# Graph transformer layer with edge-biased attention after an on-chip edge sort

A Trainium2 kernel in raw Bass, and a series of changes to it. Each change is traced through the code, then its result is given.

The first phase sorts the edges by source row. TensorE counts one-hot bins in PSUM, and the Vector `step` turns them into one target position per edge in `pos_i`. The Activation `fill` packs eight biases and the destination into `rec_w`, and Pool scatters each record to `records`, with four steps per tile of 128 rows and the QKV projections interleaved. The second phase gathers records, queries and key/value rows and runs a running-maximum softmax, the output projection, the later norms and the MLP. `region_c` is laid out twice, once for each phase, and semaphore counts order the queues: `pos_ready` and `rec_ready` release a scatter, and `SCAT` tells when its buffers are free again.

## The inputs

The reference program's inputs, by name, type and shape:

~~~text
x: float32 [4096, 512]
src: int32 [131072]
dst: int32 [131072]
edge_attr_8: float32 [131072, 8]
L0_gnn_Wq: float32 [512, 512]
L0_gnn_bq: float32 [512]
L0_gnn_Wk: float32 [512, 512]
L0_gnn_bk: float32 [512]
L0_gnn_Wv: float32 [512, 512]
L0_gnn_bv: float32 [512]
L0_gnn_Wo: float32 [512, 512]
L0_gnn_bo: float32 [512]
L0_gnn_ln1_g: float32 [512]
L0_gnn_ln1_b: float32 [512]
L0_gnn_ln2_g: float32 [512]
L0_gnn_ln2_b: float32 [512]
L0_gnn_W1: float32 [512, 1024]
L0_gnn_b1: float32 [1024]
L0_gnn_W2: float32 [1024, 512]
L0_gnn_b2: float32 [512]
~~~

## The kernel

This version passes the check below. Parts that the changes do not touch are left out, as marked.

~~~python
from contextlib import ExitStack
import concourse.bass as bass
from concourse import mybir
F32 = mybir.dt.float32
BF16 = mybir.dt.bfloat16
I32 = mybir.dt.int32
I16 = mybir.dt.int16
ALU = mybir.AluOpType
ACT = mybir.ActivationFunctionType
AX = mybir.AxisListType
P = 128
HEADS = 8
GROUP = 8
SUB = GROUP // 2
STREAMS = 8
SIDE = STREAMS // 2
REC = 12
LO = 64
EPS = 1e-5
PAIRS = GROUP // 2
PEEL = 5
RING = 3
FRONT = PEEL * GROUP
PAD_BIAS = -3.0e38
FLOOR = -1.0e38
TINY = 1.0e-30
RESET_AT = 240
SEED = float(0x5F3759DF - (1 << 31))
WHOLE = 12582912.0
NO_COL = 1 << 20
def layer_kernel(nc, x, src, dst, edge_bias, Wq, bq, Wk, bk, Wv, bv, Wo, bo, ln1_g, ln1_b,
                 ln2_g, ln2_b, W1, b1, W2, b2, out):
    L, C = x.shape
    E = src.shape[0]
    HID = W1.shape[1]
    D = C // HEADS
    NT = L // P
    KT = C // P
    HT = HID // P
    HI = L // LO
    COLS = E // P
    STEPS = COLS // STREAMS
    SPI = STEPS // NT
    TB = COLS // P
    RPP = L // P
    NAREA = (E // GROUP + 6 * L) // PEEL
    NBLK = NAREA * PEEL
    SH = SUB * HEADS
    FOLD = P // SH
    PADN = 80
    SCALE = float(D) ** -0.5
# ... lines 52 to 55 left out
    srcT = nc.dram_tensor("srcT", [COLS, P], I16, kind="Internal").ap()
    hiT = nc.dram_tensor("hiT", [COLS, P], I16, kind="Internal").ap()
    records = nc.dram_tensor("records", [NBLK * GROUP, REC], F32, kind="Internal").ap()
    row_info = nc.dram_tensor("row_info", [L, 4], F32, kind="Internal").ap()
    row_key = nc.dram_tensor("row_key", [L], F32, kind="Internal").ap()
    bias_rows = nc.dram_tensor("bias_rows", [3, 3 * C], BF16, kind="Internal").ap()
    q_rows = nc.dram_tensor("q_rows", [L, C], F32, kind="Internal").ap()
    x_rows = nc.dram_tensor("x_rows", [L, 2 * C], F32, kind="Internal").ap()
    kv = nc.dram_tensor("kv", [L, 2 * C], F32, kind="Internal").ap()
    blocks = records.rearrange("(n g) r -> n (g r)", g=GROUP)
    areas = records.rearrange("(n g) r -> n (g r)", g=FRONT)
    with ExitStack() as ctx:
        def sb(name, shape, dt=F32):
            return ctx.enter_context(nc.sbuf_tensor(name, shape, dt))
        def sem(name):
            return ctx.enter_context(nc.semaphore(name))
        HALF = GROUP * 2 * C
        region_a = sb("region_a", [P, RING * HALF])
        KV = [region_a[:, r * HALF:(r + 1) * HALF].rearrange("p (s c) -> p s c", s=GROUP) for r in range(RING)]
        pos_a = [0]
        def early(words):
            v = region_a[:, pos_a[0]:pos_a[0] + words]
            pos_a[0] += words
            return v
        edge_sb = early(COLS * HEADS)
        src_f, hi_f = (early(COLS) for _ in range(2))
        hi_b, lo_b = (early(COLS // 2).bitcast(BF16) for _ in range(2))
        int_a, int_b, dst_i = (early(COLS).bitcast(I32) for _ in range(3))
        x_in = early(C)
        srcb = [early(STREAMS * P // 2).bitcast(I16) for _ in range(2)]
# ... lines 86 to 96 left out
        REGION_C = 17536
        region_c = sb("region_c", [P, REGION_C])
        pos_c = [0]
        def part(words):
            v = region_c[:, pos_c[0]:pos_c[0] + words]
            pos_c[0] += words
            return v
# ... lines 104 to 107 left out
        greater = part(L // 2).bitcast(BF16)
        pad_rec = part(PADN * REC).rearrange("p (k r) -> p k r", k=PADN)
        hist_f = part(SIDE * LO)
        hist = part(STREAMS * LO)[0:HI, :].rearrange("h (s l) -> h s l", s=STREAMS)
# ... lines 112 to 116 left out
        hi_oh = [part(STREAMS * HI // 2).bitcast(BF16).rearrange("p (l s) -> p l s", s=STREAMS) for _ in range(2)]
        lo_oh = [part(STREAMS * LO // 2).bitcast(BF16).rearrange("p (l s) -> p l s", s=STREAMS) for _ in range(2)]
        bins = part(STREAMS * LO // 2).bitcast(BF16).rearrange("p (l s) -> p l s", s=STREAMS)
        zeros_bf = part(STREAMS * LO // 2).bitcast(BF16)
        tri, triT, shifted = part(P), part(P), part(P)
        iota_i = part(P).bitcast(I32)
        deg, width, cum, blk, ones_lo, rid_f, key_w = (part(LO)[0:HI, :] for _ in range(7))
        deg_i, nb_i, rid_i = (part(LO)[0:HI, :].bitcast(I32) for _ in range(3))
        info_w = part(4 * LO)[0:HI, :].rearrange("h (l w) -> h l w", w=4)
        iota_f = part(P)
        key_col = part(RPP)
        rank_f, rank_t, rank_p = part(1), part(1), part(1)
        place_oh, tile_info = part(P), part(NT * 4).rearrange("p (t w) -> p t w", w=4)
        widest = part(NT)
        info_sb = part(RPP * 4).rearrange("p (j w) -> p j w", w=4)
        rec_w = [part(STREAMS * REC).rearrange("p (s r) -> p s r", s=STREAMS) for _ in range(SPI)]
        rank_w, base_w = part(STREAMS), part(STREAMS)
        used_sort = pos_c[0]
        pos_c[0] = 0
        row_q = part(2 * C)
        rec_all = part(4 * FRONT * REC).rearrange("p (s r) -> p s r", r=REC)
        x_w = part(2 * C)
        turned_in, turned_out = part(C), part(C)
        att, z2n = turned_in, turned_in
        attT, z2T = turned_out, part(C)
        s_all, z2 = part(2 * C), part(C)
        hT = part(HID)
        prods = part(GROUP * C).rearrange("p (s c) -> p s c", s=GROUP)
        vw = part(GROUP * C).rearrange("p (s c) -> p s c", s=GROUP)
        scT_sb, vT_sb = part(2 * P), part(C)
        assert max(used_sort, pos_c[0]) <= REGION_C
        pos_i = [sb(f"pos_i{i}", [P, STREAMS], I32) for i in range(SPI)]
        part_i = sb("part_i", [P, 1], I32)
        part_f = sb("part_f", [P, 1])
        side_i = sb("side_i", [P, 1], I32)
        side_f = sb("side_f", [P, 1])
        ones_bf = sb("ones_bf", [3, P], BF16)
        ident = sb("ident", [P, P])
        fold = sb("fold", [P, SH])
        quarter_f = sb("quarter_f", [P, 1])
        quarter_i = sb("quarter_i", [P, 1], I32)
        eps_t = sb("eps_t", [P, 1])
        offs = sb("offs", [HI, 1])
        ng_f = sb("ng_f", [NT, 1])
        ng_i = sb("ng_i", [NT, 1], I32)
        counts = sb("counts", [1, NT + 1], I32)[:, :]
        ln1_cols = sb("ln1_cols", [P, 2, KT])
        ln2_cols = sb("ln2_cols", [P, 2, KT])
# ... lines 165 to 175 left out
        row_l = sb("row_l", [P, 4])
        row_x = sb("row_x", [P, 1], I32)
        page = sb("page", [P, 1])
        past = sb("past", [P, 1])
        area_i = sb("area_i", [P, 1], I32)
        cols = [sb(f"cols{r}", [P, GROUP], I32) for r in range(RING)]
        out_idx = sb("out_idx", [P, 1], I32)
        sc = sb("sc", [P, GROUP + 1, HEADS])
        pr = sb("pr", [P, GROUP + 2, HEADS])
        m_run = sb("m_run", [P, HEADS])
        l_run = sb("l_run", [P, HEADS])
        l_inv = sb("l_inv", [P, HEADS])
        singles = [ctx.enter_context(nc.psum_tensor(f"bank{i}", [P, 512], F32)) for i in range(4)]
        wide_ps = [ctx.enter_context(nc.psum_tensor(f"wide{b}", [P, 2, 512], F32)) for b in range(2)]
        bank = [singles[0], wide_ps[1][:, 0, :], singles[1], singles[2], singles[3], wide_ps[0][:, 0, :], wide_ps[0][:, 1, :], wide_ps[1][:, 1, :]]
        hist_ps = bank[3][0:HI, :]
        count_ps = bank[0][:, 0:SIDE * LO]
        turn_ps = bank[2]
        rows_ps = bank[0][:, SIDE * LO:SIDE * LO + NT * 4]
        qkv_ps = [bank[3], bank[4], bank[3]]
        scT_ps, sc_ps = bank[0][:, 0:2 * P], bank[0][:, 2 * P:2 * P + 2 * SH]
        vT_ps, acc_ps = bank[1], bank[7]
        wo_ps, y_ps = bank[3], bank[4]
        h_ps = bank[5:7]
        names = """kv00 kv01 kv02 kv03 kv10 kv11 kv12 kv13 kv20 kv21 kv22 kv23 more_loaded rec_loaded src_loaded edges_loaded weights_loaded consts_a pad_ready
            table_cleared bias_cut bias_out bias_in hist_in hist_turned keys_ready turned turned_sb turned_out onehots_free onehots_ready hist_done prefix_in
            prefix_out info_ready info_out keys_loaded srcb0 srcb1 srcb_used hit_ready g_done sel_free oh1_ready
            counted1 table_ready pos_ready rec_ready scat0 scat1 scat2 scat3 x_loaded stats1 std1 z1_ready z1_turned z1_sb x_out
            qkv_done qkv_sb qkv_out place_ready placed rows_ready ng_turned ng_ready ng_out phase1_dve phase1_act
            phase1_pe weights2 q_loaded xb_ready xb_loaded cols_ready cols_free row_ready prods_a prods_b scT_ready
            scT_sb_ready sc_summed sc_ready p_ready v_pair0 v_pair1 v_pair2 v_pair3 summed0 summed1 summed2 summed3 landed0 landed1 landed2 landed3 vT_sb_ready acc_ready acc_taken
            att_ready att_turned
            att_sb wo_done z2_ready z2_turned z2_sb h_done0 h_done1 h_act0 h_act1 h_ready0 h_ready1 y_done y_taken out_ready out_sent consts_c
            s_ready quiet restarted pool_held dve_held sp_held""".split()
        S = {n: sem(n) for n in names}
        SRCB = [S["srcb0"], S["srcb1"]]
        SCAT = [S[f"scat{j}"] for j in range(SPI)]
        DMA_COUNTS = [S[f"kv{r}{pair}"] for r in range(RING) for pair in range(PAIRS)] + [S["more_loaded"]]
        H_ACT, H_READY = [S["h_act0"], S["h_act1"]], [S["h_ready0"], S["h_ready1"]]
        H_DONE = [S["h_done0"], S["h_done1"]]
        LANDED = [S[f"landed{pair}"] for pair in range(PAIRS)]
        V_READY = [S[f"v_pair{pair}"] for pair in range(PAIRS)]
        SUMMED = [S[f"summed{pair}"] for pair in range(PAIRS)]
        PRODS = [S["prods_a"], S["prods_b"]]
        KVS = [[S[f"kv{h}{pair}"] for pair in range(PAIRS)] for h in range(RING)]
        block = ctx.enter_context(nc.Block())
        def load_count(eng, t):
            return eng.value_load(counts[0:1, bass.ds(t, 1)], min_val=3, max_val=NBLK)
        def count_after(eng, t):
            return load_count(eng, eng.snap(nc.s_assert_within(t + 1, 1, NT, skip_runtime_bounds_check_because="t is a tile")))
        def tiles(eng):
            if eng.engine == mybir.EngineType.PE:
                return nc.Fori(0, NT, engines=[eng.engine], hint_back_edge=True)
            return nc.Fori(0, NT, engines=[eng.engine], head_slot={eng.engine: 0})
        def further(eng, n, body):
            with eng.If(n > 3):
                with nc.Fori(3, n, engines=[eng.engine], head_slot={eng.engine: 0} if eng.engine == mybir.EngineType.PE else None) as i:
                    body(i)
            eng.nop()
        @block.sync
        def _(sp):
# ... lines 237 to 239 left out
            sp.wait_ge(S["pad_ready"], 3)
            flat = records.rearrange("(n p k) r -> n p (k r)", p=P, k=PADN)
            for n in range(flat.shape[0]):
                sp.dma_start(flat[n], pad_rec[:, :, :].rearrange("p k r -> p (k r)")).then_inc(S["table_cleared"], 16)
# ... lines 244 to 275 left out
            def load_chunks(st, b):
                sp.wait_ge(S["srcb_used"], st + 1)
                sp.dma_start(srcb[b], chunk[bass.ds(st, 1), :].broadcast_to([P, STREAMS * P])).then_inc(SRCB[b], 16)
                for side in range(2):
                    of = slice(side * SIDE * P, (side + 1) * SIDE * P)
                    sp.dma_start(hib[b][side * HI:(side + 1) * HI, :], chunk_hi[bass.ds(st, 1), of].broadcast_to([HI, SIDE * P])).then_inc(SRCB[b], 16)
            sp.dma_start(x_in, x[0:P, :]).then_inc(S["x_loaded"], 16)
            for b in range(2):
                load_chunks(b, b)
            with tiles(sp) as it:
                sp.wait_ge(S["xb_ready"], it + 1)
                sp.dma_start(x_rows[bass.ts(it, P), :], xb_row).then_inc(S["x_out"], 16)
                for j in range(2, SPI):
                    load_chunks(it * SPI + j, j % 2)
                with sp.If(it < NT - 1):
                    nxt = nc.s_assert_within(it + 1, 1, NT - 1, skip_runtime_bounds_check_because="the If has it < NT - 1")
                    nxt = sp.snap(nxt)
                    sp.wait_ge(S["z1_ready"], it + 1)
                    sp.dma_start(x_in, x[bass.ts(nxt, P), :]).then_inc(S["x_loaded"], 16)
                    for b in range(2):
                        load_chunks(nxt * SPI + b, b)
# ... lines 297 to 339 left out
                        with sp.Else():
                            arrived(2)
                    with sp.If(sp.snap(i) == 1):
                        sp.reg_mov(coming, count_after(sp, t))
        @block.gpsimd
        def _(pool):
            def hold(semaphore, value):
                pool.wait_ge(semaphore, value)
                pool.sem_inc(S["pool_held"], 1)
            pool.iota(iota_i[:, :], pattern=[[1, P]], base=0, channel_multiplier=0).then_inc(S["consts_a"], 1)
            pool.iota(part_i[:, :], pattern=[[0, 1]], base=0, channel_multiplier=1).then_inc(S["consts_a"], 1)
            pool.iota(rid_i[:, :], pattern=[[1, LO]], base=0, channel_multiplier=LO).then_inc(S["consts_a"], 1)
            pool.memset(pad_rec[:, :, 0:HEADS], PAD_BIAS).then_inc(S["pad_ready"], 1)
            pool.memset(pad_rec[:, :, HEADS:HEADS + 1].bitcast(I32), NO_COL).then_inc(S["pad_ready"], 1)
            pool.memset(pad_rec[:, :, HEADS + 1:REC], 0.0).then_inc(S["pad_ready"], 1)
            for w in rec_w:
                pool.memset(w[:, :, HEADS + 1:REC], 0.0).then_inc(S["consts_c"], 1)
            pool.memset(region_a[:, used_early:], 0.0).then_inc(S["consts_c"], 1)
            pool.wait_ge(S["consts_c"], SPI + 1)
            pool.wait_ge(S["table_cleared"], 16 * (NBLK * GROUP // (P * PADN)))
            with tiles(pool) as it:
                for j in range(SPI):
                    hold(S["pos_ready"], it * SPI + j + 1)
                    hold(S["rec_ready"], it * SPI + j + 1)
                    for s in range(STREAMS):
                        pool.indirect_dma_start(records, bass.IndirectOffsetOnAxis(ap=pos_i[j][:, s:s + 1], axis=0),
                                                rec_w[j][:, s, :], None).then_inc(SCAT[j], 16)
            for j in range(SPI):
                pool.wait_ge(SCAT[j], 16 * STREAMS * NT)
            pool.wait_ge(S["qkv_out"], 32 * NT)
            pool.wait_ge(S["x_out"], 16 * NT)
            pool.wait_ge(S["phase1_dve"], 1)
            pool.wait_ge(S["phase1_act"], 1)
            pool.wait_ge(S["ng_out"], 16)
            pool.wait_ge(S["phase1_pe"], 1)
            pool.wait_ge(S["rows_ready"], 1)
            names = "groups now ring side off page_left late pages since n_resets n_late n_row n_sent n_x count ahead left".split()
            groups, now, ring, side, off, page_left, late, pages, since, n_resets, n_late, n_row, n_sent, n_x, count, ahead, left = (
                pool.alloc_register(f"pool_{name}") for name in names)
            for r in (groups, ring, side, off, late, pages, since, n_resets, n_late, n_row, n_sent, n_x, ahead):
                pool.reg_mov(r, 0)
            pool.reg_mov(now, 1)
            def take_rows(to, of):
                pool.tensor_copy(to, of).then_inc(S["row_ready"], 1)
                pool.reg_add(n_row, n_row, 1)
                hold(S["row_ready"], pool.snap(n_row))
            def load_tile(u):
                pool.indirect_dma_start(rec_all[:, u * FRONT:(u + 1) * FRONT, :].rearrange("p s r -> p (s r)"), None, areas,
                                        bass.IndirectOffsetOnAxis(ap=row_w[:, 1:2].bitcast(I32), axis=0)).then_inc(S["rec_loaded"], 16)
                pool.indirect_dma_start(row_q[:, u * C:(u + 1) * C], None, q_rows,
                                        bass.IndirectOffsetOnAxis(ap=row_w[:, 0:1].bitcast(I32), axis=0)).then_inc(S["q_loaded"], 16)
            def load_x(u):
                take_rows(row_x[:, :], tile_row(u)[:, 0:1])
                pool.indirect_dma_start(x_w, None, x_rows, bass.IndirectOffsetOnAxis(ap=row_x[:, 0:1], axis=0)).then_inc(S["xb_loaded"], 16)
            def send(u):
                pool.indirect_dma_start(out, bass.IndirectOffsetOnAxis(ap=out_idx[:, 0:1], axis=0), s_all[:, u * C:(u + 1) * C], None).then_inc(S["out_sent"], 16)
            def tile_row(u):
                return row_all[:, u, :].rearrange("p a w -> p (a w)").bitcast(I32)
            def late_page(t):
                take_rows(row_l[:, :].bitcast(I32), tile_row(bass.ds(t, 1)))
                with pool.If(pool.snap(pages) > 0):
                    pool.tensor_scalar(page[:, :], page[:, :], 1.0, None, ALU.add).then_inc(S["row_ready"], 1)
                with pool.Else():
                    pool.memset(page[:, :], 1.0).then_inc(S["row_ready"], 1)
# ... lines 404 to 408 left out
                hold(S["row_ready"], pool.snap(n_row))
                pool.tensor_scalar(area_i[:, :], row_l[:, 1:2].bitcast(I32), page[:, 0:1], past[:, 0:1], ALU.add, ALU.max).then_inc(S["row_ready"], 1)
                pool.reg_add(n_row, n_row, 1)
                hold(S["row_ready"], pool.snap(n_row))
                pool.reg_add(n_late, n_late, 1)
                def load(at):
                    pool.indirect_dma_start(rec_all[:, at * FRONT:(at + 1) * FRONT, :].rearrange("p s r -> p (s r)"), None, areas,
                                            bass.IndirectOffsetOnAxis(ap=area_i[:, 0:1], axis=0)).then_inc(S["more_loaded"], 16)
                with pool.If(pool.snap(late) > 0):
                    load(3)
# ... lines 419 to 435 left out
            def take_cols(r, of):
                pool.tensor_copy(cols[r][:, :], rec_all[:, bass.ds(pool.snap(of, min_val=0, max_val=4 * FRONT - GROUP), GROUP), HEADS].bitcast(I32)
                                 ).then_inc(S["cols_ready"], 1)
# ... lines 439 to 459 left out
            def tail_rows(t):
                with pool.If(t > 3):
                    pool.reg_add(n_sent, n_sent, 1)
                    hold(S["out_ready"], pool.snap(n_sent))
                    with pool.If(pool.snap(side) > 0):
                        send(1)
                    with pool.Else():
                        send(0)
                pool.nop()
            def tail_input(t):
                with pool.If(t > 1):
                    pool.reg_add(n_x, n_x, 1)
                    hold(S["s_ready"], pool.snap(n_x))
                    load_x(bass.ds(pool.snap(nc.s_assert_within(t - 2, 0, NT - 3, skip_runtime_bounds_check_because="the If has t > 1")), 1))
                pool.nop()
            def next_tile(t):
                with pool.If(t < NT - 1):
                    hold(S["q_loaded"], t * 16 + 16)
                    coming = pool.snap(nc.s_assert_within(t + 1, 1, NT - 1, skip_runtime_bounds_check_because="the If has t < NT - 1"))
                    take_rows(row_w[:, :].bitcast(I32), tile_row(bass.ds(coming, 1)))
                    with pool.If(pool.snap(side) > 0):
                        load_tile(0)
                    with pool.Else():
                        load_tile(1)
                    pool.reg_mov(count, load_count(pool, coming))
                pool.nop()
            take_rows(row_w[:, :].bitcast(I32), tile_row(slice(0, 1)))
            load_tile(0)
            pool.reg_mov(count, load_count(pool, 0))
# ... lines 489 to 520 left out
            load_x(slice(NT - 2, NT - 1))
            hold(S["s_ready"], NT)
            load_x(slice(NT - 1, NT))
            for k in range(NT - 2, NT + 1):
                hold(S["out_ready"], k)
                send((k - 1) % 2)
            pool.wait_ge(S["out_sent"], 16 * NT)
        @block.scalar
        def _(act):
            for i, to in enumerate((qx_row, kv_row)):
                for b0 in range(0, TB, 4):
                    w = min(4, TB - b0) * P
                    act.wait_ge(S["turned"], i * ((TB + 3) // 4) + b0 // 4 + 1)
                    last = act.copy(to.bitcast(I16)[:, b0 * P:b0 * P + w], bank[2 * i + b0 // 4][:, 0:w])
                last.then_inc(S["turned_sb"], 1)
            act.wait_ge(S["consts_c"], SPI)
            act.wait_ge(S["edges_loaded"], 32)
            act.wait_ge(S["weights_loaded"], 16 * 13)
            act.wait_ge(S["info_ready"], 1)
            with tiles(act) as it:
                def table(j):
                    st = it * SPI + j
                    act.wait_ge(S["counted1"], st + 1)
                    act.wait_ge(S["g_done"], st)
                    act.copy(table_sb, count_ps).then_inc(S["table_ready"], 1)
                def fill(j):
                    st = it * SPI + j
                    act.wait_ge(SCAT[j], it * (16 * STREAMS))
                    act.copy(rec_w[j][:, :, 0:HEADS],
                             edge_sb[:, bass.ds(st * (STREAMS * HEADS), STREAMS * HEADS)].rearrange("p (s h) -> p s h", s=STREAMS)
                             )
                    act.copy(rec_w[j][:, :, HEADS:HEADS + 1].rearrange("p s o -> p (s o)").bitcast(I32),
                             dst_i[:, bass.ds(st * STREAMS, STREAMS)]).then_inc(S["rec_ready"], 1)
                act.wait_ge(S["stats1"], it + 1)
                act.activation(std[:, :], mv[:, 1:2], ACT.Sqrt, bias=eps_t[:, :]).then_inc(S["std1"], 1)
                table(0)
                fill(0)
                act.wait_ge(S["z1_turned"], it + 1)
                for c in range(KT):
                    last = act.activation(zT1[:, c * P:(c + 1) * P], turn_ps[:, c * P:(c + 1) * P], ACT.Identity,
                                          bias=ln1_cols[:, 1, c:c + 1], scale=ln1_cols[:, 0, c:c + 1])
                last.then_inc(S["z1_sb"], 1)
                rows = (qx_row[:, 0:C], kv_row[:, 0:C], kv_row[:, C:2 * C])
                def keep(w):
                    act.wait_ge(S["qkv_done"], it * 3 + w + 1)
                    act.activation(rows[w], qkv_ps[w][:, :], ACT.Copy, scale=SCALE if w == 0 else 1.0).then_inc(S["qkv_sb"], 1)
                for j in range(1, SPI):
                    table(j)
                    fill(j)
# ... lines 570 to 588 left out
            def take_scT():
                act.wait_ge(S["scT_ready"], now)
                act.wait_ge(S["sc_summed"], groups)
                act.copy(scT_sb, scT_ps).then_inc(S["scT_sb_ready"], 1)
            def take_vT():
                act.wait_ge(SUMMED[3], now)
                act.wait_ge(S["acc_ready"], groups)
                act.copy(vT_sb, vT_ps[:, :]).then_inc(S["vT_sb_ready"], 1)
            def exponents():
                act.wait_ge(S["sc_ready"], now)
                act.activation(pr[:, 0:GROUP + 1, :], sc[:, :, :], ACT.Exp).then_inc(S["p_ready"], 1)
                act.drain()
# ... lines 601 to 614 left out
            def turn_att(k):
                act.wait_ge(S["att_turned"], k)
                act.copy(attT, turn_ps[:, :]).then_inc(S["att_sb"], 1)
            def turn_z2(k):
                act.wait_ge(S["z2_turned"], k + 1)
                for c in range(KT):
                    last = act.activation(z2T[:, c * P:(c + 1) * P], turn_ps[:, c * P:(c + 1) * P], ACT.Identity,
                                          bias=ln2_cols[:, 1, c:c + 1], scale=ln2_cols[:, 0, c:c + 1])
                last.then_inc(S["z2_sb"], 1)
# ... lines 624 to 680 left out
        def _(dve):
            def hold(semaphore, value):
                dve.wait_ge(semaphore, value)
                dve.sem_inc(S["dve_held"], 1)
# ... lines 685 to 717 left out
            def one_hots(b, c0):
                dve.tensor_tensor(hi_oh[b][:, :, :], hi_b[:, bass.ds(c0, STREAMS)].unsqueeze(1).broadcast_to([P, HI, STREAMS]),
                                  bins[:, 0:HI, :], ALU.is_equal)
                return dve.tensor_tensor(lo_oh[b][:, :, :], lo_b[:, bass.ds(c0, STREAMS)].unsqueeze(1).broadcast_to([P, LO, STREAMS]),
                                         bins[:, :, :], ALU.is_equal)
# ... lines 723 to 753 left out
            for s in range(1, STREAMS):
                dve.tensor_tensor(start_tab[:, s, :], start_tab[:, s - 1, :], hist[:, s - 1, :], ALU.add)
                dve.drain()
            dve.tensor_copy(info_w[:, :, 0], rid_f[:, :])
# ... lines 758 to 780 left out
            def hits(b, n):
                dve.wait_ge(SRCB[b], n * 48)
                dve.tensor_scalar(hitT[b], hib[b], side_f[:, 0:1], None, ALU.is_equal).then_inc(S["hit_ready"], 1)
            hits(0, 1)
            with tiles(dve) as it:
                def step(j):
                    st = it * SPI + j
                    b = j % 2
                    dve.wait_ge(S["counted1"], st)
                    one_hots(b, st * STREAMS).then_inc(S["oh1_ready"], 1)
                    dve.drain()
                    for s in range(STREAMS):
                        last = dve.scalar_tensor_tensor(eq[:, s * P:(s + 1) * P], srcb[b][:, s * P:(s + 1) * P],
                                                        src_f[:, bass.ds(st * STREAMS + s, 1)], tri[:, :],
                                                        ALU.is_equal, ALU.mult, accum_out=rank_w[:, s:s + 1])
                    last.then_inc(S["srcb_used"], 1)
                    if j < SPI - 1:
                        hits(1 - b, it * (SPI // 2) + (j + 1) // 2 + 1)
                    else:
                        with dve.If(it < NT - 1):
                            hits(0, (it + 1) * (SPI // 2) + 1)
                    dve.wait_ge(S["g_done"], st + 1)
                    dve.tensor_tensor(sel.rearrange("p (a s l) -> p a s l", a=2, s=SIDE),
                                      wide_ps[b][:, :, 0:SIDE * LO].rearrange("p a (s l) -> p a s l", s=SIDE),
                                      lo_oh[b][:, :, :].rearrange("p l (a s) -> p a s l", a=2), ALU.mult).then_inc(S["sel_free"], 1)
                    dve.drain()
                    dve.tensor_reduce(base_w[:, :], sel.rearrange("p (s l) -> p s l", s=STREAMS), AX.X, ALU.add)
                    dve.drain()
                    dve.wait_ge(SCAT[j], it * (16 * STREAMS))
                    dve.tensor_tensor(pos_i[j][:, :], base_w[:, :], rank_w[:, :], ALU.add).then_inc(S["pos_ready"], 1)
                dve.wait_ge(S["x_loaded"], it * 16 + 16)
                dve.bn_stats(stats[:, :], x_in)
                dve.drain()
                dve.bn_aggr(mv[:, 0:2], stats[:, :]).then_inc(S["stats1"], 1)
                dve.wait_ge(S["x_out"], it * 16)
                dve.tensor_tensor(xb_row[:, 0:C], x_in, bo_all, ALU.add)
                dve.tensor_tensor(xb_row[:, C:2 * C], x_in, b2_all, ALU.add).then_inc(S["xb_ready"], 1)
                step(0)
                dve.wait_ge(S["std1"], it + 1)
                dve.reciprocal(rstd[:, 0:1], std[:, :])
                dve.drain()
                dve.wait_ge(S["z1_turned"], it)
                dve.tensor_scalar(z1, x_in, mv[:, 0:1], rstd[:, 0:1], ALU.subtract, ALU.mult).then_inc(S["z1_ready"], 1)
                step(1)
                dve.tensor_scalar(greater, keys_all, key_col[:, bass.ds(it, 1)], 0.0, ALU.is_gt, ALU.add, accum_out=rank_f)
                dve.drain()
                dve.tensor_scalar(rank_t, rank_f, 1.0 / P, 0.5 / P - 0.5, ALU.mult, ALU.add)
                dve.drain()
                dve.tensor_scalar(rank_t, rank_t, WHOLE, WHOLE, ALU.add, ALU.subtract)
                dve.drain()
                dve.scalar_tensor_tensor(rank_p, rank_t, -float(P), rank_f, ALU.mult, ALU.add)
                dve.drain()
                dve.wait_ge(S["placed"], it)
                dve.tensor_scalar(place_oh, iota_f[:, :], rank_p, None, ALU.is_equal)
                dve.scalar_tensor_tensor(tile_info[:, :, :], iota_f[:, 0:NT].unsqueeze(2).broadcast_to([P, NT, 4]), rank_t,
                                         info_sb[:, bass.ds(it, 1), :].broadcast_to([P, NT, 4]), ALU.is_equal, ALU.mult).then_inc(S["place_ready"], 1)
                for j in range(2, SPI):
                    step(j)
            dve.wait_ge(S["placed"], NT)
            dve.wait_ge(S["counted1"], STEPS + 1)
            rows_in = rows_ps.rearrange("p (t w) -> p t w", w=4)
            dve.tensor_copy(widest, rows_in[:, :, 3])
            dve.tensor_copy(row_all[:, :, 0:2].bitcast(I32), rows_in[:, :, 0:2])
            dve.tensor_copy(row_all[:, :, 2:4], rows_in[:, :, 2:4])
            dve.drain().then_inc(S["rows_ready"], 1)
# ... lines 846 to 862 left out
            def slots(reg):
                return region_a[:, bass.ds(dve.snap(reg, min_val=0, max_val=(RING - 1) * HALF), HALF)].rearrange("p (s c) -> p s c", s=GROUP)
            def heads(ap):
                return ap.rearrange("p (h d) -> p h d", h=HEADS)
            def products():
                q = row_q[:, bass.ds(dve.snap(q_at, min_val=0, max_val=C), C)]
# ... lines 869 to 877 left out
            def weigh():
                kv_in = slots(was)
                dve.wait_ge(S["p_ready"], groups)
                for s in range(2, GROUP - 2, 2):
                    dve.wait_ge(SUMMED[s // 2], groups)
                    dve.tensor_tensor(vw[:, s:s + 2, :].rearrange("p s (h d) -> p s h d", h=HEADS),
                                      kv_in[:, s:s + 2, C:2 * C].rearrange("p s (h d) -> p s h d", h=HEADS),
                                      pr[:, s + 1:s + 3, :].unsqueeze(3).broadcast_to([P, 2, HEADS, D]),
                                      ALU.mult).then_inc(V_READY[s // 2], 1)
            def scale():
                dve.wait_ge(S["acc_ready"], groups)
                dve.tensor_tensor(heads(acc_ps[:, :]), heads(acc_ps[:, :]), pr[:, 0, :].unsqueeze(2).broadcast_to([P, HEADS, D]),
                                  ALU.mult).then_inc(S["acc_taken"], 1)
            def add_weights():
                dve.tensor_tensor(pr[:, GROUP + 1, :], l_run[:, :], pr[:, 0, :], ALU.mult)
                dve.drain()
                dve.tensor_reduce(l_run[:, :], pr[:, 1:GROUP + 2, :].rearrange("p s h -> p h s"), AX.X, ALU.add)
            def first_weights():
                dve.tensor_reduce(l_run[:, :], pr[:, 1:GROUP + 1, :].rearrange("p s h -> p h s"), AX.X, ALU.add)
            def finish(k):
                dve.tensor_scalar(l_inv[:, :], l_run[:, :], TINY, None, ALU.max)
                dve.drain()
                dve.reciprocal(l_inv[:, :], l_inv[:, :])
                dve.drain()
                dve.wait_ge(S["z2_turned"], k)
                dve.wait_ge(S["acc_ready"], groups)
                dve.tensor_tensor(heads(att), heads(acc_ps[:, :]), l_inv[:, :].unsqueeze(2).broadcast_to([P, HEADS, D]), ALU.mult).then_inc(S["att_ready"], 1)
                dve.drain().then_inc(S["acc_taken"], 1)
            def softmax(bias):
# ... lines 907 to 914 left out
            def silu(k, a):
                of = slice(a * HID // 2, (a + 1) * HID // 2)
                dve.wait_ge(H_ACT[a], k)
                dve.scalar_tensor_tensor(hT[:, of], h_ps[a][:, :], 1.0, hT[:, of], ALU.add, ALU.mult).then_inc(H_READY[a], 1)
            def summed(reg):
                return s_all[:, bass.ds(dve.snap(reg, min_val=0, max_val=C), C)]
            def last_norm(k, u, s_w):
                dve.wait_ge(S["y_done"], k + 1)
                dve.tensor_tensor(s_w, s_w, y_ps[:, :], ALU.add).then_inc(S["y_taken"], 1)
                dve.drain()
                dve.bn_stats(stats[:, :], s_w)
# ... lines 926 to 955 left out
            def residual(s_w):
                dve.tensor_tensor(s_w, z2, x_w[:, C:2 * C], ALU.add).then_inc(S["s_ready"], 1)
                dve.drain()
            def body(t, stage):
# ... lines 960 to 1038 left out
            def half(u):
                return s_all[:, (u % 2) * C:(u % 2 + 1) * C]
# ... lines 1041 to 1058 left out
        def _(pe):
# ... lines 1060 to 1069 left out
            def count(b):
                for s in range(SIDE):
                    for side in range(2):
                        last = pe.matmul(count_ps[side * HI:(side + 1) * HI, s * LO:(s + 1) * LO], hi_oh[b][:, :, side * SIDE + s],
                                         lo_oh[b][:, :, side * SIDE + s], start=False, stop=True, skip_group_check=True)
                return last
            with pe.Fori(0, STEPS // 2) as i:
                for b in range(2):
                    pe.wait_ge(S["onehots_ready"], i * 2 + b + 1)
                    count(b).then_inc(S["onehots_free"], 1)
            pe.wait_ge(S["onehots_free"], STEPS + 2)
            pe.sem_inc(S["hist_done"], 1)
            pe.wait_ge(S["hist_in"], 1)
# ... lines 1083 to 1090 left out
            for side, of in enumerate((ident, shifted)):
                last = pe.matmul(count_ps, of[0:HI, :], start_tab[:, side * SIDE:(side + 1) * SIDE, :].rearrange("h s l -> h (s l)"),
                                 start=False, stop=True, skip_group_check=True)
            last.then_inc(S["counted1"], 1)
            pe.wait_ge(S["weights_loaded"], 16 * 13)
            pe.wait_ge(S["bias_in"], 16)
            pe.sem_inc(S["sel_free"], 1)
            with tiles(pe) as it:
                def place():
                    pe.wait_ge(S["place_ready"], it + 1)
                    pe.matmul(rows_ps, place_oh, tile_info[:, :, :].rearrange("p t w -> p (t w)"), start=False, stop=True,
                              skip_group_check=True).then_inc(S["placed"], 1)
                def step(j):
                    st = it * SPI + j
                    b = j % 2
                    pe.wait_ge(S["hit_ready"], st + 1)
                    pe.wait_ge(S["table_ready"], st + 1)
                    pe.wait_ge(S["sel_free"], st)
                    for s in range(SIDE):
# ... lines 1110 to 1115 left out
                    if j == 2:
                        place()
                    count(b).then_inc(S["counted1"], 1)
                def project(w):
                    pe.wait_ge(S["qkv_sb"], it * 3 + w // 2)
                    pe.matmul(qkv_ps[w][:, :], ones_bf[:, :], bias_bf[:, w * C:(w + 1) * C], start=True, stop=False)
                    for c in range(KT):
                        last = pe.matmul(qkv_ps[w][:, :], zT1[:, c * P:(c + 1) * P], Wqkv[:, w, c, :],
                                         start=False, stop=c == KT - 1)
                    last.then_inc(S["qkv_done"], 1)
                step(0)
                pe.wait_ge(S["z1_ready"], it + 1)
                for c in range(KT):
                    last = pe.transpose(turn_ps[:, c * P:(c + 1) * P], z1[:, c * P:(c + 1) * P], ident[:, :])
                last.then_inc(S["z1_turned"], 1)
                for j in range(1, SPI):
                    step(j)
                    if j == 1:
                        pe.wait_ge(S["z1_sb"], it + 1)
                    project(j - 1)
                for w in range(SPI - 1, 3):
                    project(w)
            pe.wait_ge(S["rows_ready"], 1)
            pe.wait_ge(S["z1_sb"], NT)
            pe.transpose(turn_ps[0:NT, 0:P], widest, ident[:, :]).then_inc(S["ng_turned"], 1)
            pe.wait_ge(S["qkv_done"], 3 * NT)
            pe.sem_inc(S["phase1_pe"], 1)
            pe.wait_ge(S["qkv_sb"], 3 * NT)
            pe.wait_ge(S["sel_free"], STEPS + 1)
            pe.wait_ge(S["ng_out"], 16)
            groups, now, ahead, count, coming, older, oldest = (pe.alloc_register(f"pe_{n}") for n in ("groups", "now", "ahead", "count", "coming", "older", "oldest"))
# ... lines 1147 to 1164 left out
            def turn_scores():
                pe.wait_ge(S["scT_sb_ready"], now)
                for a in range(2):
                    last = pe.matmul(sc_ps[:, a * SH:(a + 1) * SH], scT_sb[:, a * P:(a + 1) * P], fold[:, :], start=True, stop=True)
                last.then_inc(S["sc_summed"], 1)
# ... lines 1170 to 1179 left out
            def turn_sum(first=False):
                pe.wait_ge(S["vT_sb_ready"], groups)
                pe.wait_ge(S["acc_taken"], groups)
                for c in range(KT):
                    last = pe.matmul(acc_ps[:, c * P:(c + 1) * P], vT_sb[:, c * P:(c + 1) * P], ident[:, :],
                                     start=first and c == 0, stop=c == KT - 1, is_transpose=True, skip_group_check=True)
                last.then_inc(S["acc_ready"], 1)
            def turn_att(k):
                pe.wait_ge(S["att_ready"], k)
                for c in range(KT):
                    last = pe.transpose(turn_ps[:, c * P:(c + 1) * P], att[:, c * P:(c + 1) * P], ident[:, :])
                last.then_inc(S["att_turned"], 1)
            def out_proj(k):
                pe.wait_ge(S["weights2"], 48)
                pe.wait_ge(S["att_sb"], k)
                for c in range(KT):
                    last = pe.matmul(wo_ps[:, :], attT[:, c * P:(c + 1) * P], Wo_sb[:, c, :], start=c == 0, stop=c == KT - 1)
                last.then_inc(S["wo_done"], 1)
            def turn_z2(k):
                pe.wait_ge(S["z2_ready"], k)
                for c in range(KT):
                    last = pe.transpose(turn_ps[:, c * P:(c + 1) * P], z2n[:, c * P:(c + 1) * P], ident[:, :])
                last.then_inc(S["z2_turned"], 1)
            def up(k, a):
                if a == 0:
                    pe.wait_ge(S["z2_sb"], k)
                for m in range(a * HT // 2, (a + 1) * HT // 2):
                    for c in range(KT):
                        last = pe.matmul(h_ps[m // 4][:, (m % 4) * P:(m % 4 + 1) * P], W1_sb[:, c, m * P:(m + 1) * P],
                                         z2T[:, c * P:(c + 1) * P], start=c == 0, stop=c == KT - 1)
                last.then_inc(H_DONE[a], 1)
            def down(k, a):
                pe.wait_ge(H_READY[a], k)
                if a == 0:
                    pe.wait_ge(S["y_taken"], k)
                for m in range(a * HT // 2, (a + 1) * HT // 2):
                    last = pe.matmul(y_ps[:, :], hT[:, m * P:(m + 1) * P], W2_sb[:, m, :], start=m == 0, stop=m == HT - 1)
                if a == 1:
                    last.then_inc(S["y_done"], 1)
# ... lines 1219 to 1295 left out
_INS = ["x", "src", "dst", "edge_attr_8"] + ["L0_gnn_" + n for n in (
    "Wq", "bq", "Wk", "bk", "Wv", "bv", "Wo", "bo", "ln1_g", "ln1_b", "ln2_g", "ln2_b", "W1", "b1", "W2", "b2")]
def kernel(**inputs):
# ... lines 1299 to 1304 left out
    for name in _INS:
        a = _np.ascontiguousarray(inputs[name])
        arrays[f"in_{name}_dram"] = a
        args.append(nc.dram_tensor(f"in_{name}_dram", a.shape, _mybir.dt.from_np(a.dtype), kind="ExternalInput").ap())
    shape = inputs["x"].shape
    args.append(nc.dram_tensor("out_0_dram", shape, _mybir.dt.float32, kind="ExternalOutput").ap())
# ... lines 1311 to 1314 left out
~~~

## The check

Each version is built for the chip and then run in the instruction-level simulator with its race detector on. The run must end, and the outputs must be finite and agree with the reference within bounds. A version can fail by a data race (a PSUM bank conflict among them), a semaphore race, a deadlock, NaN or inf, wrong values, a read of memory that it has not written, or a refusal by the build. The simulator fills memory that was never written with NaN and refuses most reads of bytes that still belong to an earlier tile.

## Change 1, to the kernel above

~~~diff
--- before.py
+++ after.py
@@ -533,7 +533,7 @@
                     act.wait_ge(S["turned"], i * ((TB + 3) // 4) + b0 // 4 + 1)
                     last = act.copy(to.bitcast(I16)[:, b0 * P:b0 * P + w], bank[2 * i + b0 // 4][:, 0:w])
                 last.then_inc(S["turned_sb"], 1)
-            act.wait_ge(S["consts_c"], SPI)
+            act.wait_ge(S["consts_c"], 2)
             act.wait_ge(S["edges_loaded"], 32)
             act.wait_ge(S["weights_loaded"], 16 * 13)
             act.wait_ge(S["info_ready"], 1)
~~~

The Activation queue's opening wait on `consts_c` is lowered from `SPI` to 2, so it may go on after two of Pool's `rec_w` memsets. Two things are to be checked: whether `fill` writes no byte of `rec_w[2]` or `rec_w[3]` that a memset still pending also writes, and whether Pool's scatters read each `rec_w` buffer only after its memset has completed.

Pool clears each buffer with `pool.memset(w[:, :, HEADS + 1:REC], 0.0)`. With `HEADS` 8 and `REC` 12, that is words 9, 10 and 11 of every record. `fill(j)` writes `rec_w[j][:, :, 0:HEADS]`, which is words 0 to 7, and `rec_w[j][:, :, HEADS:HEADS + 1]`, which is word 8 as a 4-byte integer. `fill` reads nothing from `rec_w`. A memset of `rec_w[2]` or `rec_w[3]` that is still pending therefore shares no byte with `fill(2)` or `fill(3)`, and the two need no order between them.

`consts_c` is raised five times, by the four memsets and by the one on `region_a`. Pool itself executes `pool.wait_ge(S["consts_c"], SPI + 1)`, which is five, ahead of its tile loop. Five is reached only when every one of those memsets has completed. Each scatter also holds for `rec_ready` of its step, so words 0 to 8 are filled as well. All 12 words that a scatter reads are written by then, and the lowered wait for 2 is reached on the way to 5.

Verdict: it passes the check.

Result: the version passed the check.

## Change 2, on top of change 1

~~~diff
--- before.py
+++ after.py
@@ -145,7 +145,7 @@
         vw = part(GROUP * C).rearrange("p (s c) -> p s c", s=GROUP)
         scT_sb, vT_sb = part(2 * P), part(C)
         assert max(used_sort, pos_c[0]) <= REGION_C
-        pos_i = [sb(f"pos_i{i}", [P, STREAMS], I32) for i in range(SPI)]
+        pos_i = [sb(f"pos_i{i}", [P, STREAMS], I32) for i in range(2)]
         part_i = sb("part_i", [P, 1], I32)
         part_f = sb("part_f", [P, 1])
         side_i = sb("side_i", [P, 1], I32)
@@ -200,7 +200,7 @@
         names = """kv00 kv01 kv02 kv03 kv10 kv11 kv12 kv13 kv20 kv21 kv22 kv23 more_loaded rec_loaded src_loaded edges_loaded weights_loaded consts_a pad_ready
             table_cleared bias_cut bias_out bias_in hist_in hist_turned keys_ready turned turned_sb turned_out onehots_free onehots_ready hist_done prefix_in
             prefix_out info_ready info_out keys_loaded srcb0 srcb1 srcb_used hit_ready g_done sel_free oh1_ready
-            counted1 table_ready pos_ready rec_ready scat0 scat1 scat2 scat3 x_loaded stats1 std1 z1_ready z1_turned z1_sb x_out
+            counted1 table_ready pos_ready rec_ready scat0 scat1 x_loaded stats1 std1 z1_ready z1_turned z1_sb x_out
             qkv_done qkv_sb qkv_out place_ready placed rows_ready ng_turned ng_ready ng_out phase1_dve phase1_act
             phase1_pe weights2 q_loaded xb_ready xb_loaded cols_ready cols_free row_ready prods_a prods_b scT_ready
             scT_sb_ready sc_summed sc_ready p_ready v_pair0 v_pair1 v_pair2 v_pair3 summed0 summed1 summed2 summed3 landed0 landed1 landed2 landed3 vT_sb_ready acc_ready acc_taken
@@ -209,7 +209,7 @@
             s_ready quiet restarted pool_held dve_held sp_held""".split()
         S = {n: sem(n) for n in names}
         SRCB = [S["srcb0"], S["srcb1"]]
-        SCAT = [S[f"scat{j}"] for j in range(SPI)]
+        SCAT = [S["scat0"], S["scat1"]]
         DMA_COUNTS = [S[f"kv{r}{pair}"] for r in range(RING) for pair in range(PAIRS)] + [S["more_loaded"]]
         H_ACT, H_READY = [S["h_act0"], S["h_act1"]], [S["h_ready0"], S["h_ready1"]]
         H_DONE = [S["h_done0"], S["h_done1"]]
@@ -352,20 +352,20 @@
             pool.memset(pad_rec[:, :, 0:HEADS], PAD_BIAS).then_inc(S["pad_ready"], 1)
             pool.memset(pad_rec[:, :, HEADS:HEADS + 1].bitcast(I32), NO_COL).then_inc(S["pad_ready"], 1)
             pool.memset(pad_rec[:, :, HEADS + 1:REC], 0.0).then_inc(S["pad_ready"], 1)
-            for w in rec_w:
-                pool.memset(w[:, :, HEADS + 1:REC], 0.0).then_inc(S["consts_c"], 1)
+            pool.memset(rec_w[0][:, :, HEADS + 1:REC], 0.0).then_inc(S["consts_c"], 1)
+            pool.memset(rec_w[1][:, :, HEADS + 1:REC], 0.0).then_inc(S["consts_c"], 1)
             pool.memset(region_a[:, used_early:], 0.0).then_inc(S["consts_c"], 1)
-            pool.wait_ge(S["consts_c"], SPI + 1)
+            pool.wait_ge(S["consts_c"], 3)
             pool.wait_ge(S["table_cleared"], 16 * (NBLK * GROUP // (P * PADN)))
             with tiles(pool) as it:
                 for j in range(SPI):
                     hold(S["pos_ready"], it * SPI + j + 1)
                     hold(S["rec_ready"], it * SPI + j + 1)
                     for s in range(STREAMS):
-                        pool.indirect_dma_start(records, bass.IndirectOffsetOnAxis(ap=pos_i[j][:, s:s + 1], axis=0),
-                                                rec_w[j][:, s, :], None).then_inc(SCAT[j], 16)
-            for j in range(SPI):
-                pool.wait_ge(SCAT[j], 16 * STREAMS * NT)
+                        pool.indirect_dma_start(records, bass.IndirectOffsetOnAxis(ap=pos_i[j % 2][:, s:s + 1], axis=0),
+                                                rec_w[j % 2][:, s, :], None).then_inc(SCAT[j % 2], 16)
+            for h in range(2):
+                pool.wait_ge(SCAT[h], 16 * STREAMS * STEPS // 2)
             pool.wait_ge(S["qkv_out"], 32 * NT)
             pool.wait_ge(S["x_out"], 16 * NT)
             pool.wait_ge(S["phase1_dve"], 1)
@@ -545,11 +545,11 @@
                     act.copy(table_sb, count_ps).then_inc(S["table_ready"], 1)
                 def fill(j):
                     st = it * SPI + j
-                    act.wait_ge(SCAT[j], it * (16 * STREAMS))
-                    act.copy(rec_w[j][:, :, 0:HEADS],
+                    act.wait_ge(SCAT[j % 2], (it * (SPI // 2) + j // 2) * 16 * STREAMS)
+                    act.copy(rec_w[j % 2][:, :, 0:HEADS],
                              edge_sb[:, bass.ds(st * (STREAMS * HEADS), STREAMS * HEADS)].rearrange("p (s h) -> p s h", s=STREAMS)
                              )
-                    act.copy(rec_w[j][:, :, HEADS:HEADS + 1].rearrange("p s o -> p (s o)").bitcast(I32),
+                    act.copy(rec_w[j % 2][:, :, HEADS:HEADS + 1].rearrange("p s o -> p (s o)").bitcast(I32),
                              dst_i[:, bass.ds(st * STREAMS, STREAMS)]).then_inc(S["rec_ready"], 1)
                 act.wait_ge(S["stats1"], it + 1)
                 act.activation(std[:, :], mv[:, 1:2], ACT.Sqrt, bias=eps_t[:, :]).then_inc(S["std1"], 1)
@@ -806,8 +806,8 @@
                     dve.drain()
                     dve.tensor_reduce(base_w[:, :], sel.rearrange("p (s l) -> p s l", s=STREAMS), AX.X, ALU.add)
                     dve.drain()
-                    dve.wait_ge(SCAT[j], it * (16 * STREAMS))
-                    dve.tensor_tensor(pos_i[j][:, :], base_w[:, :], rank_w[:, :], ALU.add).then_inc(S["pos_ready"], 1)
+                    dve.wait_ge(SCAT[b], (it * (SPI // 2) + j // 2) * 16 * STREAMS)
+                    dve.tensor_tensor(pos_i[b][:, :], base_w[:, :], rank_w[:, :], ALU.add).then_inc(S["pos_ready"], 1)
                 dve.wait_ge(S["x_loaded"], it * 16 + 16)
                 dve.bn_stats(stats[:, :], x_in)
                 dve.drain()
~~~

Four sets of `pos_i`, `rec_w` and `SCAT` in use become two, picked by step parity, with new counts in the waits on `SCAT` and `consts_c`. Two things are to be checked: whether the `SCAT` counts in `fill` and `step` cover every scatter of the step two earlier and can be reached, and whether three `consts_c` increments satisfy every wait on that semaphore and cover the buffers still used.

With four steps to a tile, step `it * SPI + j` has `it * 2 + j // 2` earlier steps of its parity. Each of those issues 8 scatters of 16, so 128, on `SCAT[j % 2]`. Both waits ask for `(it * (SPI // 2) + j // 2) * 16 * STREAMS`, which is that whole sum. The step's own scatters cannot supply any of it, because Pool holds for this step's `pos_ready` and `rec_ready`, raised only after the waits. Full completion alone satisfies the count, so `pos_i[b]` and `rec_w[j % 2]` are free. It is reachable: Pool's step two back needs only counts that Vector and ACT raised earlier, and steps 0 and 1 wait for 0. Pool's closing wait is 128 for each of the `STEPS // 2` steps of a parity.

`consts_c` is raised three times, for `rec_w[0]`, `rec_w[1]` and `region_a`. ACT waits for 2 and Pool for 3, ahead of its loop. The scatters read only those two buffers, whose words 9 to 11 are cleared by then; `fill` writes words 0 to 8.

Verdict: it passes the check.

Result: the version passed the check.

## Change 3, on top of change 2

~~~diff
--- before.py
+++ after.py
@@ -129,7 +129,7 @@
         place_oh, tile_info = part(P), part(NT * 4).rearrange("p (t w) -> p t w", w=4)
         widest = part(NT)
         info_sb = part(RPP * 4).rearrange("p (j w) -> p j w", w=4)
-        rec_w = [part(STREAMS * REC).rearrange("p (s r) -> p s r", s=STREAMS) for _ in range(SPI)]
+        rec_w = [part(STREAMS * REC).rearrange("p (s r) -> p s r", s=STREAMS) for _ in range(2)]
         rank_w, base_w = part(STREAMS), part(STREAMS)
         used_sort = pos_c[0]
         pos_c[0] = 0
~~~

The list `rec_w` is allocated with two buffers instead of four, which moves `rank_w` and `base_w` down in `region_c` and lowers `used_sort`. Two things are to be checked: whether every remaining index into `rec_w` is 0 or 1, and whether the second layout's buffers that now share bytes with `rank_w` and `base_w` are first written only after the last sort-phase access to them.

The printed uses of `rec_w` are the memsets of `rec_w[0]` and `rec_w[1]`, and `rec_w[j % 2]` in Pool's scatter and in `fill`. No index above 1 remains. `part` hands out consecutive words, so `rank_w` and `base_w`, 8 words each, land on the first 16 words of the former `rec_w[2]`, which the version it starts from neither writes nor reads. `used_sort` falls by 192, so the assert against `REGION_C` still holds.

The last sort-phase access to both is Vector's add into `pos_i[b]`, which raises `pos_ready`. Pool holds for that count at every step, so its gathers into the second layout come after it. Vector itself passes `dve.drain().then_inc(S["rows_ready"], 1)` before its second phase, and a drain waits until the engine is idle (the Trainium skill, "PSUM — Partial Sum Buffer"). Pool and PE both wait for `rows_ready`, and ACT's printed copies into the second layout read PSUM that PE fills after that wait. Every second-layout write shown follows the last use of the two moved buffers.

Verdict: it passes the check.

Result: the version passed the check.

## Change 4, to the kernel above

~~~diff
--- before.py
+++ after.py
@@ -362,10 +362,10 @@
                     hold(S["pos_ready"], it * SPI + j + 1)
                     hold(S["rec_ready"], it * SPI + j + 1)
                     for s in range(STREAMS):
-                        pool.indirect_dma_start(records, bass.IndirectOffsetOnAxis(ap=pos_i[j][:, s:s + 1], axis=0),
-                                                rec_w[j][:, s, :], None).then_inc(SCAT[j], 16)
-            for j in range(SPI):
-                pool.wait_ge(SCAT[j], 16 * STREAMS * NT)
+                        pool.indirect_dma_start(records, bass.IndirectOffsetOnAxis(ap=pos_i[j % 2][:, s:s + 1], axis=0),
+                                                rec_w[j % 2][:, s, :], None).then_inc(SCAT[j % 2], 16)
+            for h in range(2):
+                pool.wait_ge(SCAT[h], 16 * STREAMS * STEPS // 2)
             pool.wait_ge(S["qkv_out"], 32 * NT)
             pool.wait_ge(S["x_out"], 16 * NT)
             pool.wait_ge(S["phase1_dve"], 1)
~~~

Pool's scatter loop and the waits after it now pick `pos_i`, `rec_w` and `SCAT` by step parity; `fill` and the Vector `step` still index by `j`. Two things are to be checked: whether the buffers Pool scatters hold the positions and records of the current step, and whether every `SCAT[j]` that `fill` and `step` wait on receives the increments they count.

Vector's `step(2)` in tile 0 writes `pos_i[2]`, and `fill(2)` writes `rec_w[2]`. They raise `pos_ready` and `rec_ready` to 3, and Pool's step 2 then scatters with `pos_i[0]` and `rec_w[0]`. Those still hold step 0's positions and records, since their next writers belong to tile 1. The first scatter of step 2 thus writes the same rows of `records` as the first scatter of step 0.

Nothing orders the two. In tile 0 every wait on `SCAT[j]` in `fill` and `step` is for `it * (16 * STREAMS)`, which is 0, so Pool's holds carry no completion of step 0. The Trainium skill's "DMA: Bandwidth & Descriptors" says that two DMAs through one engine and queue may finish their writes in either order. This is a write-write race on `records`. The doubled bytes are equal, but step 2's own edges are never scattered, so `records` would be wrong too.

The second place is also broken: `SCAT[2]` and `SCAT[3]` receive nothing, and tile 1 waits for 128 on each. Step 2 of tile 0 comes before that.

Verdict: it fails with a data race.

Result: the version failed with a data race.

~~~text
RaceCondition: Single-core race (core 0)
WRITE(records) without proper synchronization with prior op WRITE(records) that updates scat0 to 16, but this WRITE only waited on scat0 >= 0. Both are SDMA packets (numbered per (queue, engine) ring, over the whole run, in the order their producers registered them): prior is packet #0 on SWDGE queue 0 (qPoolDynamic) engine 0; current is packet #16 on SWDGE queue 0 (qPoolDynamic) engine 0: same ring (engine 0), but no packet from #0 up to (not including) #16 carries DMB or WB, and a bit on the later packet itself orders nothing before it. Remedy: DMB or WB on the earlier packet (or one between [cut]
[cut]
~~~
